# A change to a kernel

A Trainium2 kernel in raw Bass. Each change is traced through the code before it is run; then its result is given, and at the end why.

## The inputs

From the reference program:

~~~python
kernel_name = 'mk_pixart_resid_d2_seqx_r2_3b6e33'
~~~

The reference program's inputs, by name, type and shape:

~~~text
x: float32 [4, 2048, 512]
ctx_1024: float32 [4, 77, 512]
condB_tau: float32 [4]
fside_BxS2_0: float32 [4, 77]
L0_xcond_Wq: float32 [512, 512]
L0_xcond_bq: float32 [512]
L0_xcond_Wk: float32 [512, 512]
L0_xcond_bk: float32 [512]
L0_xcond_Wv: float32 [512, 512]
L0_xcond_bv: float32 [512]
L0_xcond_Wo: float32 [512, 512]
L0_xcond_bo: float32 [512]
L0_ffn_Win: float32 [512, 64]
L0_ffn_bin_: float32 [64]
L0_ffn_W1: float32 [64, 16]
L0_ffn_b1: float32 [64, 16]
L0_ffn_W2: float32 [64, 16]
L0_ffn_b2: float32 [64]
L0_ffn_Wout: float32 [64, 512]
L0_ffn_bout: float32 [512]
L1_xcond_Wq: float32 [512, 512]
L1_xcond_bq: float32 [512]
L1_xcond_Wk: float32 [512, 512]
L1_xcond_bk: float32 [512]
L1_xcond_Wv: float32 [512, 512]
L1_xcond_bv: float32 [512]
L1_xcond_Wo: float32 [512, 512]
L1_xcond_bo: float32 [512]
L1_ffn_ln_w: float32 [512]
L1_ffn_ln_b: float32 [512]
L1_ffn_Wqkv: float32 [1536, 512]
L1_ffn_Wout_l: float32 [512, 512]
L1_ffn_rt_q: float32 [1, 512]
L1_ffn_rt_kv: float32 [1, 512]
L1_ffn_gamma: float32 [512]
L1_ffn_Wq: float32 [512, 512]
L1_ffn_Wkv: float32 [1024, 512]
L1_ffn_Wout_h: float32 [512, 512]
L1_ffn_null_kv: float32 [2, 8, 64]
L1_ffn_null_q: float32 [512]
~~~

## The kernel

This version passes the check below. Parts that the changes do not touch are left out, as marked.

~~~python
import math
from collections import deque
from contextlib import ExitStack
import concourse.bass as bass
from concourse import mybir
ALU = mybir.AluOpType
ACT = mybir.ActivationFunctionType
X = mybir.AxisListType.X
F = mybir.dt.float32
I32 = mybir.dt.int32
R = mybir.dt.float32r
B, S, D = 4, 2048, 512
NK = 77
NQ, NKV = 256, 512
NT = B * S // 128
NB = NT // 4
# ... lines 17 to 26 left out
    def tick(self, ins, name, by=1):
        if name not in self.sem:
            self.sem[name] = self.stack.enter_context(self.nc.semaphore(name))
            self.val[name] = 0
        ins.then_inc(self.sem[name], by)
        self.val[name] += by
        return (name, self.val[name])
    def need(self, eng, *tokens):
        for t in tokens:
            if t is None:
                continue
            if isinstance(t, list):
                self.need(eng, *t)
                continue
            name, v = t
            key = (str(eng.engine), name)
            if self.seen.get(key, 0) < v:
                eng.wait_ge(self.sem[name], v)
                self.seen[key] = v
    def all(self):
        return list(self.val.items())
class Slots:
    def __init__(self, n):
        self.reset(range(n) if isinstance(n, int) else n)
    def reset(self, ids):
        self.ready = deque((k, []) for k in ids)
    def take(self):
        assert self.ready, "taken before it was given back"
        return self.ready.popleft()
    def give(self, k, *toks):
        self.ready.append((k, list(toks)))
class Later:
    def __init__(self):
        self.q, self.turn = (deque(), deque()), 0
    def add(self, gen, which=0):
        self.q[which].append(gen)
        return gen
# ... lines 64 to 75 left out
    def finish(self, gen):
        while gen in self.q[0] or gen in self.q[1]:
            self.one(0 if gen in self.q[0] else 1)
# ... lines 79 to 85 left out
def build(nc, a, out, parts="ABC"):
    PE, V, A, G, SY = nc.tensor, nc.vector, nc.scalar, nc.gpsimd, nc.sync
    with ExitStack() as top:
        fl = Flow(nc, top)
        tick, need = fl.tick, fl.need
        def dram(name, shape):
            return nc.dram_tensor(name, shape, F, kind="Internal").ap()
        X3d = dram("x3_scratch", (B * S, D))
        X2d = dram("x2_scratch", (B * S, D))
        Yd = dram("y_scratch", (B * S, D))
        Vd = dram("v_scratch", (2, B, 16, NK, 33))
        cumd = dram("cum_scratch", (8, S))
# ... lines 98 to 100 left out
        def load(dst, src, name, eng=SY):
            return tick(eng.dma_start(dst, src), name, 16)
        sb = alloc(top)
        ps = top.enter_context(nc.psum_tensor("ps", [128, 8, 512], F))
# ... lines 105 to 109 left out
        cols = sb("cols", [128, 16])
        scol = sb("scol", [128, 2, NT])
        mvx = sb("mvx", [128, NT, 2])
# ... lines 113 to 116 left out
        idx = sb("idx", [128, 24], I32)
        idxs = sb("idxs", [128, 24], I32)
        st = sb("st", [128, 2, 4, 6])
# ... lines 120 to 123 left out
        xn = sb("xn", [128, 3, D])
        Xn = Slots(3)
        On = sb("On", [128, 2, D])
        Ons = Slots(2)
# ... lines 128 to 158 left out
        def turn4(src, t_src, give, dst, w_dst, name, lo=None):
            kt, w = Ts.take()
            need(PE, w, t_src, t_ident)
            for c in range(4):
                m = PE.transpose(ps[:, kt, 128 * c:128 * c + 128], src[:, 128 * c:128 * c + 128], ident[:, :])
            tok = tick(m, "pe." + name)
            give(tok)
            res = ps[:, kt, :].rearrange("p (c n) -> p c n", c=4)
            if lo is None:
                need(A, tok, w_dst)
                te = tick(A.copy(dst, res), "a." + name)
            else:
                need(A, tok, w_dst)
                th = tick(A.copy(dst, res), "a.hi")
                def low():
                    need(V, th, tok, w_dst)
                    te = tick(V.tensor_tensor(lo, res, dst.bitcast(F), ALU.subtract), "v.lo")
                    Ts.give(kt, te)
                    return te
                return low
            Ts.give(kt, te)
            return te
        def mms(outp, pairs, w):
            need(PE, w)
            for i, (l, r) in enumerate(pairs):
                m = PE.matmul(outp, l, r, start=(i == 0), stop=(i == len(pairs) - 1))
            return m
        def mms3(outp, parts, w, first=True, final=True):
            need(PE, w)
            for i, (lh, ll, rh, rl) in enumerate(parts):
                PE.matmul(outp, lh, rh, start=(first and i == 0), stop=False)
                PE.matmul(outp, lh, rl, start=False, stop=False)
                m = PE.matmul(outp, ll, rh, start=False, stop=(final and i == len(parts) - 1))
            return m
        with ExitStack() as pa:
# ... lines 194 to 197 left out
            xT = [sb(f"xT{i}", [128, 2, 4, D], R) for i in (0, 1)]
            OTp = [sb(f"OTp{i}", [128, 2, 4, 128], R) for i in (0, 1)]
            bq = sb("bq", [128, 2, 4])
            bo = sb("bo", [128, D])
            cF = sb("cF", [128, D])
# ... lines 203 to 236 left out
            xslot = {}
            def load_x(L, i):
                k, w = XBs.take()
                need(SY, w, x2_tok.get(i) if L else None)
                xslot[L, i] = k
                t_x[L, i] = load(XB[:, k, :, :], X2[i] if L else xin[i], f"ld.x{k}")
# ... lines 243 to 277 left out
            def setup_kv(L):
# ... lines 279 to 292 left out
                for b in range(B):
# ... lines 294 to 303 left out
                    tok2 = tick(SY.dma_start(Vd[L, b].rearrange("h k e -> k h e"), stage[:, :, :]), "st.V", 16)
# ... lines 305 to 308 left out
            def setup_rest():
                need(V, t_small)
                tok = tick(V.scalar_tensor_tensor(fcol[:, 8:16], fcol[:, 0:8], fcol[:, 24:25], fcol[:, 8:16],
                                                  ALU.mult, ALU.add), "v.setup")
                tok = tick(V.tensor_copy(b2t[:, :], fcol[0:64, 25:26].broadcast_to([64, 128])), "v.setup")
                km, w = Ms.take()
                need(PE, tok, t_small)
                tok = tick(mms(ps[:, km, :], [(b2t[:, :], Wout[0:64, :])], w), "pe.setup")
                need(V, tok)
                tok = tick(V.tensor_tensor(cF[:, :], ps[:, km, :], cF[:, :], ALU.add), "v.setup")
# ... lines 319 to 321 left out
            t_d = tick(V.tensor_scalar(dlt[:, :, :], dlt[:, :, :], 1.0 / math.sqrt(32.0), None, ALU.mult), "v.setup")
# ... lines 323 to 330 left out
            t_f = t_cF = setup_rest()
            QTs.give(1, split_w(Wo, QT[:, 1, :, :], "o", t_wo))
            split_w(Win, zx[:, :].rearrange("p (k m) -> p k m", k=4), "in", t_win)
            KVs = Slots(2)
            kv = {}
            def load_kv(L, b):
# ... lines 337 to 342 left out
                need(SY, w, t_zero, t_V[L])
                for c, i, k0, n, r0, c0 in SEGS:
                    tv = load(VB[k][r0:r0 + n, :, c, c0:c0 + 33],
                              Vd[L, b].rearrange("(g i) k e -> i k g e", i=4)[i, k0:k0 + n], "ld.VB")
# ... lines 347 to 351 left out
            def prep(L, i, row, t_row, proj):
                bk = blks[L, i]
                xb = XB[:, bk.x, :, :]
                k, t_rs = yield from ln_stats(lambda t: xb[:, t, :], lambda t: bk.ready[t])
                yield
                kx, w = XTs.take()
                ready = []
                def ln(t):
                    kn, tn = ln_apply(k, t, xb[:, t, :], t_rs, bk.ready[t])
                    need(G, tn, t_row)
                    ready.append(tick(G.tensor_tensor(xb[:, t, :], xb[:, t, :], row, ALU.add), "g.bias"))
                    return kn, tn
                nxt = ln(0)
                yield
                for t in range(4):
                    kn, tn = nxt
                    nxt = ln(t + 1) if t < 3 else None
# ... lines 369 to 376 stand in the diff
            def qproj(L):
                def go(bk, kx, te):
                    kq, wq_ = QTs.take()
                    for c in range(4):
                        km, w = Ms.take()
                        need(PE, te, t_w["q"])
                        tok = tick(mms3(ps[:, km, :], [(Wq[0][:, k, 128 * c:128 * c + 128],
                                                        Wq[1][:, k, 128 * c:128 * c + 128],
                                                        xT[0][:, kx, k, :], xT[1][:, kx, k, :])
# ... lines 386 to 391 left out
                    bk.q = (kq, tq)
                return go
            def ffn(bk, kx, te):
                ks, w1 = STs.take()
                km, w = Ms.take()
                need(PE, te, t_w["in"])
                tok = tick(mms3(ps[:, km, :], [(Win[0][:, k, :], Win[1][:, k, :], xT[0][:, kx, k, :], xT[1][:, kx, k, :])
# ... lines 399 to 406 left out
                for j in range(9):
                    if j < 8:
                        kh, w = Hs.take()
                        need(A, w)
                        th = tick(A.activation(hh[:, kh, :], sT[:, ks, :], ACT.Relu, bias=fcol[:, 8 + j:9 + j],
                                               scale=fcol[:, j:j + 1]), "a.relu")
                        new = (kh, th)
                    if j:
                        kh, t_h = old
                        need(V, t_h)
                        if j == 1:
                            ta = tick(V.tensor_scalar(acc, hh[:, kh, :], fcol[:, 16:17], None, ALU.mult), "v.acc")
                        else:
                            need(V, ta)
                            ta = tick(V.scalar_tensor_tensor(acc, hh[:, kh, :], fcol[:, 15 + j:16 + j], acc,
                                                             ALU.mult, ALU.add), "v.acc")
# ... lines 423 to 426 left out
                STs.give(ks, th)
                yield
                for t in range(4):
                    km, w = Ms.take()
                    need(PE, ta)
                    tok = tick(mms(ps[:, km, :], [(acc[:, 128 * t:128 * t + 128], Wout[:, :])], w), "pe.wout")
                    need(V, tok, bk.ready[t])
                    x = XB[:, bk.x, t, :]
                    bk.ready[t] = tick(V.tensor_tensor(x, ps[:, km, :], x, ALU.add), "v.x")
                    Ms.give(km, bk.ready[t])
                    yield
                free["acc"] = [tok]
                need(SY, bk.ready)
                x2_tok[bk.i] = tick(SY.dma_start(X2[bk.i], XB[:, bk.x, :, :]), f"st.x2{bk.i % 2}", 16)
# ... lines 441 to 443 left out
            def scores(t, gs):
                L, bk, b = t.L, t.bk, t.b
# ... lines 446 to 451 left out
                kq = bk.q[0]
                for g in gs:
                    kp, w = Ms.take()
                    need(PE, tk)
                    t.tq = tick(mms(ps[:, kp, 0:308], [(QT[:, kq, g, 128 * t.tl:128 * t.tl + 128],
                                                         KB[kb][:, g, :])], w), "pe.S")
# ... lines 458 to 464 left out
                if t.tl == 3:
# ... lines 466 to 468 left out
                tok = tick(V.tensor_reduce(mx[:, t.s, :], sv, X, ALU.max), "v.max")
                need(G, tok)
                t.sub = tick(G.tensor_tensor(sv, sv, last(mx[:, t.s, :], NK), ALU.subtract), "g.sub")
# ... lines 472 to 487 left out
            def pv(t, hf):
                kb, tk, tv = kv[t.L, t.b]
                if hf == 0:
                    t.o, t.wo_ = Ons.take()
# ... lines 492 to 504 left out
                tr = tick(V.reciprocal(rc[:, kr, :], ov[:, :, 32]), "v.rc")
                need(V, tr)
                t.on = tick(V.tensor_tensor(On[:, t.o, 256 * hf:256 * hf + 256].rearrange("p (h d) -> p h d", h=8),
                                            ov[:, :, 0:32], last(rc[:, kr, :], 32), ALU.mult), "v.On")
                Rc.give(kr, t.on)
                Ms.give(km, t.on)
                if hf == 0:
                    return
                free["PT"] = [tok]
                if t.lastkv:
# ... lines 515 to 522 stand in the diff
                    need(PE, w, t.te, t_w["o"])
                km = t.km
                m = mms3(ps[:, km, :], [(OTp[0][:, t.ot, c, :], OTp[1][:, t.ot, c, :], Wo[0][:, c, :], Wo[1][:, c, :])
                                        for c in (2 * part, 2 * part + 1)], None, part == 0, part == 1)
                if part == 0:
                    return
                tok = tick(m, "pe.Wo")
                OTs.give(t.ot, tok)
                bk = t.bk
                x = XB[:, bk.x, t.tl, :]
                need(V, tok, bk.ready[t.tl])
                tx = tick(V.tensor_tensor(x, ps[:, km, :], x, ALU.add), "v.x")
                Ms.give(km, tx)
                if t.L == 0:
                    bk.new[t.tl] = tx
                    if t.tl == 3:
                        bk.ready = bk.new
                    return
                n = 4 * bk.i + t.tl
                need(SY, tx, x3_tok.get(n - 8))
                x3_tok[n] = tick(SY.dma_start(X3d[128 * n:128 * n + 128, :], x), f"st.x3{n % 8}", 16)
                need(V, tx, free.get("sx"))
                tok = tick(V.bn_stats(sx[:, :], x), "v.sx")
                need(V, tok)
                tok = tick(V.bn_aggr(mvx[:, n, :], sx[:, :]), "v.sx")
                need(V, tok)
                tok = tick(V.tensor_scalar(vx[:, n:n + 1], mvx[:, n, 1:2], 1e-5, None, ALU.add), "v.sx")
                free["sx"] = [tok]
                need(G, tok, t_mhalf)
                t.rx = tick(G.tensor_tensor(rsx[:, n:n + 1], vx[:, n:n + 1], mhalf[:, 0:1], ALU.pow), "g.rx")
            def route_scores(t):
                if t.L == 0:
                    return
                n = 4 * t.bk.i + t.tl
                x = XB[:, t.bk.x, t.tl, :]
                need(V, t.rx, free.get("junk"), t_rt)
                ts = tick(V.tensor_scalar(zx[:, :], x, mvx[:, n, 0:1], rsx[:, n:n + 1], ALU.subtract, ALU.mult), "v.s")
                for r in range(2):
                    need(V, ts)
                    ts = tick(V.tensor_tensor_reduce(junk[:, :], zx[:, :], rt[:, r, :], 1.0, 0.0, ALU.mult, ALU.add,
# ... lines 563 to 565 left out
                t.bk.done += [x3_tok[n], ts]
                if t.tl == 3:
                    XBs.give(t.bk.x, *t.bk.done)
            x3_tok = {}
            units = [(L, i) for L in (0, 1) for i in range(NB)]
            for L, i in units:
                bk = blks[L, i] = Blk()
                bk.i, bk.new, bk.done = i, [None] * 4, []
            seq = []
            for L, i in units:
                for tl in range(4):
                    t = Tile()
                    t.L, t.bk, t.tl, t.b = L, blks[L, i], tl, i // 4
                    t.lastkv = tl == 3 and i % 4 == 3
                    seq.append(t)
            bg = Later()
            made, fed = {}, {}
            def queue_prep(L, i):
                if i % 4 == 0:
                    bg.add(load_kv(L, i // 4))
                blks[L, i].x = xslot[L, i]
                blks[L, i].ready = [t_x[L, i]] * 4
                made[L, i] = bg.add(prep(L, i, bo[:, :], t_bo, qproj(L)))
            def free_wkv():
                XBs.give(2, f_kv["k"])
                XBs.give(3, f_kv["v"])
                load_x(0, 2)
# ... lines 593 to 597 left out
            def new_q():
                k, t = wstage.pop()
                for c in range(4):
                    t_w["q"] = split(Wq[0][:, c, :], Wq[1][:, c, :], XB[:, k, c, :], t, ("pe.Q", fl.val["pe.Q"]))
                need(SY, t_w["q"], ("g.bias", fl.val["g.bias"]))
                t_bo[:] = [load(bo[:, :], a["bo1"], "ld.bo")]
                wstage.append((k, load(XB[:, k, :, :], a["wo1"], "ld.wo")))
                yield
# ... lines 606 to 610 left out
            wstage = []
            queue_prep(0, 0)
            bg.finish(made[0, 0])
            bg.add(setup_kv(1), 1)
            made_kv = bg.add(free_wkv(), 1)
            debt = 0.0
            def pieces():
                nonlocal debt
                debt += rate / 7
                while debt >= 1:
# ... lines 621 to 658 stand in the diff
                if p2 is not None:
                    otrans(p2)
                if p1 is not None:
                    ptrans(p1, 0)
                if cur is not None:
# ... lines 664 to 671 stand in the diff
                if p1 is not None:
                    ptrans(p1, 2)
                pieces()
                if p1 is not None:
                    ptrans(p1, 3)
                if p2 is not None:
                    wo(p2, 0)
# ... lines 679 to 685 stand in the diff
                if p1 is not None:
                    pv(p1, 0)
                pieces()
                if p1 is not None:
                    pv(p1, 1)
                if cur is not None:
                    softexp(cur)
                pieces()
                pieces()
                if n == 4 * (NB + 2):
                    assert len(wstage) == 0
            bg.drain()
            done = fl.all()
        for e in (PE, V, A, G, SY):
            need(e, done)
        if "B" not in parts:
            return
        with ExitStack() as pb:
# ... lines 704 to 756 stand in the diff
            Ms.give(km, t_bv)
            km, w = Ms.take()
# ... lines 759 to 765 stand in the diff
            t_bl = tick(V.tensor_scalar(bl[:, 0:4], ps[:, km, 0:4], 0.125, None, ALU.mult), "v.setup2")
# ... lines 767 to 773 stand in the diff
            need(V, tok)
            tok = tick(V.tensor_scalar(comb[:, :], comb[:, :], 1e-5, None, ALU.add), "v.setup2")
            need(G, tok)
            tok = tick(G.tensor_tensor(comb[:, :], comb[:, :], mhalf[:, 0:1].broadcast_to([128, NT]), ALU.pow), "g.comb")
            need(V, tok)
            t_comb = tick(V.tensor_tensor(comb[:, :], comb[:, :], rsx[:, :], ALU.mult), "v.setup2")
            xu = {"read": [], "tail": None}
            vt = {}
            blocks = {}
            def prep_b(bi):
                i = bi % 4
                o = {}
# ... lines 786 to 806 stand in the diff
                kq, wq_ = QUs.take()
# ... lines 808 to 814 stand in the diff
                                           scale=0.125), "a.Q")
                    Ms.give(km, tq)
                    yield
                kk, wk_ = KUs.take()
# ... lines 819 to 825 stand in the diff
                              "a.K")
                    Ms.give(km, tk)
                    yield
                need(G, tk, wk_)
                if i == 0:
                    te1 = tick(G.memset(KU[:, kk, :, 0:64], 0.0), "g.edge")
                else:
                    pk = blocks[bi - 1]["k"]
                    tick(G.tensor_copy(KU[:, pk, :, 576:640], KU[:, kk, :, 64:128]), "g.edge")
                    te1 = tick(G.tensor_copy(KU[:, kk, :, 0:64], KU[:, pk, :, 512:576]), "g.edge")
                    blocks[bi - 1]["tk"].append(te1)
                if i == 3:
                    te1 = tick(G.memset(KU[:, kk, :, 576:640], 0.0), "g.edge")
                o["tk"] = [tk, te1]
                o["q"], o["tq"], o["k"] = kq, tq, kk
                for j in range(5 if i == 3 else 4):
                    M = 128 if j < 4 else 64
# ... lines 843 to 849 stand in the diff
                                              ps[0:M, km, :].rearrange("p (h d) -> p h d", h=8),
                                              bvl[0:M, :].rearrange("p (h d) -> p h d", h=8), ALU.add), "v.V")
                    Ms.give(km, tv)
                    vt[bi // 4, 4 * i + j] = (kv_, tv)
                    yield
                xu["read"] = [tok]
            class W:
                pass
            def scores_b(t, p):
                o = blocks[t.n // 4]
                tl = t.n % 4
                if p == 0:
                    t.s, t.ws = Sws.take()
                w_s = t.ws
                which = 1 if t.n % 16 == 0 else 2 if t.n % 16 == 15 else 0
                ks, w = SPs.take()
                need(PE, w, o["tq"], o["tk"])
                for k in range(2):
                    c = 2 * p + k
                    for h in range(2):
                        m = PE.matmul(ps[:, 2 * ks + h, 256 * k:256 * k + 256],
                                      QU[64 * h:64 * h + 64, o["q"], c, 128 * tl:128 * tl + 128],
                                      KU[64 * h:64 * h + 64, o["k"], c, 128 * tl:128 * tl + 256],
                                      start=True, stop=True)
                t.tq = tick(m, "pe.S")
                need(V, t.tq, w_s, t_wl2)
                tok = tick(V.tensor_tensor(Sw[:, t.s, 1024 * p:1024 * p + 1024].rearrange("p (j n) -> p j n", j=4),
                                           ps[:, 2 * ks:2 * ks + 2, :].rearrange("p b (k n) -> p (b k) n", k=2),
                                           mid(msk[:, which, :], 4), ALU.add), "v.Sadd")
                SPs.give(ks, tok)
                if p == 0:
                    return
                if tl == 3:
                    QUs.give(o["q"], t.tq)
                    KUs.give(o["k"], t.tq)
                sv = Sw[:, t.s, :].rearrange("p (h n) -> p h n", h=8)
                need(V, tok)
                tok = tick(V.tensor_reduce(mw[:, t.s, :], sv, X, ALU.max), "v.max")
                need(G, tok)
                t.sub = tick(G.tensor_tensor(sv, sv, last(mw[:, t.s, :], 256), ALU.subtract), "g.sub")
            def exp_b(t):
                need(A, t.sub)
                t.exp = tick(A.activation(Sw[:, t.s, :], Sw[:, t.s, :], ACT.Exp), "a.exp")
            def ptrans_b(t, q):
                kt, w = Ts.take()
                need(PE, w, t.exp)
                for c in range(4):
                    o = 512 * q + 128 * c
                    m = PE.transpose(ps[:, kt, 128 * c:128 * c + 128], Sw[:, t.s, o:o + 128], ident[:, :])
                tok = tick(m, "pe.PT")
                if q == 3:
                    Sws.give(t.s, tok)
# ... lines 902 to 904 left out
            def pv_b(t, p):
                b, j = t.n // 16, t.n % 16
                v0, v1 = vt[b, j], vt[b, j + 1]
                if p == 0:
                    t.o, t.wo_ = Ons.take()
# ... lines 910 to 912 left out
                for jj in range(4):
                    bank, k = jj % 2, jj // 2
                    pos = 4 * p + 2 * bank + k
                    for ck, v in ((0, v0), (1, v1)):
                        m = PE.matmul(ps[:, km, 65 * jj:65 * jj + 65], PU[:, 2 * pos + ck, :],
                                      VU[:, v[0], 4 * p + jj, :], start=(ck == 0), stop=(ck == 1))
# ... lines 919 to 924 left out
                t.on = tick(V.tensor_tensor(On[:, t.o, 256 * p:256 * p + 256].rearrange("p (h d) -> p h d", h=4),
                                            ov[:, :, 0:64], last(rc[:, kr, 0:4], 64), ALU.mult), "v.On")
                Rc.give(kr, t.on)
                Ms.give(km, t.on)
# ... lines 929 to 931 left out
                VUs.give(v0[0], tok)
                if j == 15:
                    VUs.give(v1[0], tok)
            def wo_b(t, part):
                if part == 0:
                    t.km, w = Ms.take()
                    need(PE, w, t.te, t_wl2)
                km = t.km
                for c in (2 * part, 2 * part + 1):
                    m = PE.matmul(ps[:, km, :], OT[:, t.ot, c, :], Wlo[:, c, :], start=(c == 0), stop=(c == 3))
                if part == 0:
# ... lines 943 to 960 stand in the diff
                need(PE, w, s_tok, t_ident)
                tok = tick(PE.transpose(ps[:, kt, 0:128], scol[:, :, :].rearrange("p r n -> p (r n)"), ident[:, :]), "pe.rt")
                need(V, tok)
                tok = tick(V.tensor_copy(sr[:, :], ps[:, kt, 0:128]), "v.rt")
                Ts.give(kt, tok)
                need(V, tok)
                tok = tick(V.tensor_reduce(rcol[:, 0:1], sr[:, :], X, ALU.max), "v.rt")
                smax, na, M, part, lnv, T, cand, dd, sel = (rcol[:, i:i + 1] for i in (1, 2, 3, 4, 5, 6, 7, 8, 9))
                logk, kcol = cols[:, 4:5], cols[:, 5:6]
# ... lines 970 to 974 left out
                tok = tick(V.tensor_reduce(er[0:1, 0:8], ps[0:1, kt, 0:128].rearrange("o (g i) -> o g i", i=16), X,
# ... lines 976 to 986 left out
                tok2 = tick(V.tensor_scalar(na, logk, -1.0, math.log(S), ALU.mult, ALU.add), "v.rt")
                need(V, tok, tok2)
                yield
                for it in range(1, ITERS):
                    tok = tick(V.tensor_tensor(M, smax, na, ALU.min), "v.rt")
                    need(V, tok)
                    tok = tick(V.tensor_scalar(zr[:, :], sr[:, :], na, M, ALU.min, ALU.subtract), "v.rt")
                    need(A, tok)
                    yield
                    te = tick(A.activation(er[:, :], zr[:, :], ACT.Exp, accum_out=part), "a.rt")
                    yield
                    km, w = Ms.take()
                    need(PE, te, w)
# ... lines 1000 to 1005 left out
                    tok = tick(V.tensor_scalar(na, lnv, M, logk, ALU.add, ALU.subtract), "v.rt")
                    need(V, tok)
                tok = tick(V.tensor_scalar(zr[:, :], sr[:, :], na, None, ALU.subtract), "v.rt")
# ... lines 1009 to 1011 left out
                tok = tick(V.tensor_tensor(zr[:, :], zr[:, :], er[:, :], ALU.subtract), "v.rt")
# ... lines 1013 to 1018 left out
                for bit in range(29, -1, -1):
# ... lines 1020 to 1022 left out
                    tok = tick(V.tensor_scalar(zr[:, :], sr[:, :], cand, 0.0, ALU.is_ge, ALU.add, accum_out=part), "v.rt")
                    tok2 = tick(V.tensor_tensor(dd, cand, T, ALU.subtract), "v.rt")
# ... lines 1025 to 1032 left out
                    tok = tick(V.scalar_tensor_tensor(T, dd, sel, T, ALU.mult, ALU.add), "v.rt")
                need(V, tok)
                tok = tick(V.tensor_scalar(zr[:, :], sr[:, :], T, 0.0, ALU.is_gt, ALU.add, accum_out=rcol[:, 10:11]), "v.rt")
                tok = tick(V.tensor_scalar(er[:, :], sr[:, :], T, 0.0, ALU.is_equal, ALU.add, accum_out=rcol[:, 11:12]),
# ... lines 1037 to 1043 left out
                tok = tick(V.tensor_scalar(rcol[:, 12:13], ps[:, km, 0:1], -1.0, kcol, ALU.mult, ALU.add), "v.rt")
                need(V, tok)
                tok = tick(V.tensor_tensor(rcol[:, 13:14], rcol[:, 12:13], ps[:, km, 1:2], ALU.subtract), "v.rt")
                Ms.give(km, tok)
                yield
                t1 = tick(V.memset(cb[:, 128:256], 1.0), "v.rt")
                need(V, t1)
                tok = tick(V.tensor_tensor_scan(cb[:, 0:128], cb[:, 128:256], er[:, :], 0.0, ALU.mult, ALU.add), "v.rt")
                need(V, tok)
                tok = tick(V.tensor_scalar(cb[:, 0:128], cb[:, 0:128], rcol[:, 13:14], None, ALU.is_le), "v.rt")
                need(V, tok)
                tok = tick(V.tensor_tensor(er[:, :], er[:, :], cb[:, 0:128], ALU.mult), "v.rt")
# ... lines 1056 to 1058 left out
                tok = tick(V.tensor_tensor_scan(cb[:, 0:128], cb[:, 128:256], er[:, :], 0.0, ALU.mult, ALU.add), "v.rt")
                t1 = tick(V.tensor_scalar(zr[:, :], sr[:, :], -1.0, 1.0, ALU.mult, ALU.add), "v.rt")
# ... lines 1061 to 1065 left out
                tok = tick(PE.matmul(ps[:, km, 0:1], tri[:, :], cb[:, 127:128], start=True, stop=True), "pe.rt")
                need(V, tok)
                tok = tick(V.tensor_scalar(er[:, :], cb[:, 0:128], ps[:, km, 0:1], None, ALU.add), "v.rt")
                Ms.give(km, tok)
                need(SY, tok, tf)
                tick(SY.dma_start(cumd.rearrange("g (i n) -> (g i) n", i=16), er[:, :]), "st.rt", 16)
                t_f = tick(SY.dma_start(fd.rearrange("(p n) o -> p (n o)", n=128), zr[:, :]), "st.rt", 16)
                need(SY, t_f, tok)
                yield
                tb = []
# ... lines 1076 to 1093 stand in the diff
                    tok = tick(V.tensor_scalar(idxf[:, c0:c1], idxf[:, c0:c1], float(B * S * r), None, ALU.add), "v.idx")
                    need(V, tok)
                    tok = tick(V.tensor_copy(idxs[:, c0:c1], idxf[:, c0:c1]), "v.idx")
# ... lines 1097 to 1103 stand in the diff
            bg.drain()
            made = {1: bg.add(prep_b(1))}
            tiles = []
            for n in range(NT):
# ... lines 1108 to 1128 stand in the diff
                    p2.te = turn4(On[:, p2.o, :], p2.on, lambda tok: Ons.give(p2.o, tok), OT[:, p2.ot, :, :], w, "OT")
# ... lines 1130 to 1135 stand in the diff
                rt_.piece()
                if p1 is not None:
                    ptrans_b(p1, 1)
                bg.piece()
                rt_.piece()
                if p1 is not None:
                    ptrans_b(p1, 2)
                if p2 is not None:
                    wo_b(p2, 0)
                if p1 is not None:
                    ptrans_b(p1, 3)
                if p2 is not None:
                    wo_b(p2, 1)
                bg.piece()
                rt_.piece()
                if p1 is not None:
                    pv_b(p1, 0)
                bg.piece()
                rt_.piece()
                if p1 is not None:
                    pv_b(p1, 1)
                if cur is not None:
                    exp_b(cur)
                bg.piece()
                rt_.piece()
            bg.drain()
            rt_.drain()
            done = fl.all()
        for e in (PE, V, A, G, SY):
# ... lines 1165 to 1167 left out
        with ExitStack() as pc:
            sb = alloc(pc)
            OT = sb("OTh", [128, 2, 4, 128])
# ... lines 1171 to 1176 left out
            XH = sb("XH", [128, 6, D])
# ... lines 1178 to 1197 left out
            Bs, XHs, PHs, PTs, Qt, O2s, SHs, OHs = (Slots(2), Slots(6), Slots(3), Slots(2), Slots(2), Slots(2), Slots(3),
                                                    Slots(2))
# ... lines 1200 to 1215 left out
            def prep_c(b):
# ... lines 1217 to 1244 left out
                t_rs = tick(G.tensor_tensor(rsh[:, :], rsh[:, :], mhalf[:, 0:6], ALU.pow), "g.rstd")
# ... lines 1246 to 1264 left out
                for j, (kx, tg) in enumerate(slots):
                    kn, w = Xn.take()
                    need(V, w, t_n, tg)
                    tn = tick(V.tensor_scalar(xn[:, kn, :], XH[:, kx, :], ss[:, k, j:j + 1], None, ALU.mult), "v.rms")
                    XHs.give(kx, tn)
                    te = turn4(xn[:, kn, :], tn, lambda tok, kn=kn: Xn.give(kn, tok),
# ... lines 1271 to 1389 left out
            def out_c(g):
                o, k = hb[g.b], hb[g.b]["k"]
                ot, w = OTs.take()
                te = turn4(On[:, g.o, :], g.on, lambda tok: Ons.give(g.o, tok), OT[:, ot, :, :], w, "OT")
# ... lines 1394 to 1399 left out
                th = tick(V.scalar_tensor_tensor(oh[:, ko, :], ps[:, km, :], fg[:, k, g.qt:g.qt + 1], yg[:, k, g.qt, :],
# ... lines 1401 to 1410 left out
            bg = Later()
            bg.add(prep_c(0))
            bg.drain()
            made = {}
# ... lines 1415 to 1452 left out
def layout(inp, np):
# ... lines 1454 to 1457 left out
    for L in (0, 1):
# ... lines 1459 to 1485 left out
    cols = np.zeros((128, 16), np.float32)
# ... lines 1487 to 1525 left out
~~~

## The check

Each version is built for the chip and then run in the instruction-level simulator with its race detector on. The run must end, and the outputs must be finite and agree with the reference within bounds. A version can fail by a data race, a semaphore race, a deadlock, NaN or inf, wrong values, a read of memory that it has not written, or a refusal by the build. The simulator fills memory that was never written with NaN and refuses most reads of bytes that still belong to an earlier tile. The race detector takes semaphore waits and drains, with what follows from them, as order. Queue order serves between TensorE's matmuls and transposes, except in the row-tile case below; on another engine it does not order a compute instruction's write after an earlier compute instruction's read, whatever the distance. It also counts as data races, when nothing orders them, two engines on one PSUM bank and 32-partition quadrant, reads included; two matmuls from different row tiles of one tiling mode into one bank and quadrant; and two Pool instructions in which different Q7 cores both read or both write the same 16 partitions, the cores being counted from each operand's start partition. A wait on an engine's compute instruction covers its earlier compute instructions. Most reads of SBUF or PSUM bytes last written under another tensor's name are refused, padding included.

## Change 1, to the kernel above

~~~diff
--- before.py
+++ after.py
@@ -369,8 +369,8 @@
                     low = turn4(xn[:, kn, :], tn, lambda tok, kn=kn: Xn.give(kn, tok),
                                 xT[0][:, kx, :, 128 * t:128 * t + 128], w, "xT",
                                 xT[1][:, kx, :, 128 * t:128 * t + 128])
-                    yield
                     te = low()
+                    yield
                 bk.ready = ready
                 yield
                 yield from proj(bk, kx, te)
@@ -515,8 +515,8 @@
                     KVs.give(kb, tok, t.tq)
             def otrans(t):
                 t.ot, w = OTs.take()
-                t.low = turn4(On[:, t.o, :], t.on, lambda tok: Ons.give(t.o, tok), OTp[0][:, t.ot, :, :], w, "OT",
-                              OTp[1][:, t.ot, :, :])
+                t.te = turn4(On[:, t.o, :], t.on, lambda tok: Ons.give(t.o, tok), OTp[0][:, t.ot, :, :], w, "OT",
+                             OTp[1][:, t.ot, :, :])()
             def wo(t, part):
                 if part == 0:
                     t.km, w = Ms.take()
@@ -621,38 +621,35 @@
                     debt -= 1
                     bg.piece()
             for n in range(len(seq) + 3):
-                rate = 9.5 if n < 4 * (NB + 1) else 4.5
+                rate = 8.5 if n < 4 * (NB + 1) else 3.5
                 cur = seq[n] if n < len(seq) else None
                 p1 = seq[n - 1] if 1 <= n <= len(seq) else None
                 p2 = seq[n - 2] if 2 <= n < len(seq) + 2 else None
                 if n >= 3:
                     route_scores(seq[n - 3])
                 if cur is not None:
+                    L, i = cur.L, cur.bk.i
                     if cur.tl == 0:
-                        L, i = cur.L, cur.bk.i
                         bg.finish(made[L, i])
-                        if (L, i) == (0, 1):
-                            bg.finish(made_kv)
-                        if (L, i - 2) in fed:
-                            bg.finish(fed[L, i - 2])
-                        if L == 1 and i < 2:
-                            bg.finish(fed[0, NB - 2 + i])
-                        if (L, i) == (0, NB - 2):
+                        if (L, i) == (0, NB - 1):
+                            bg.finish(fed[NB - 3])
+                            load_x(1, 0)
+                            bg.add(new_q())
+                        elif (L, i) == (1, 0):
+                            bg.finish(fed[NB - 2])
+                            load_x(1, 1)
+                        if n // 4 + 1 < len(units):
+                            queue_prep(*units[n // 4 + 1])
+                    elif cur.tl == 2 and L == 0 and 1 <= i <= NB - 2:
+                        bg.finish(made_kv if i == 1 else fed[i - 2])
+                        if i < NB - 2:
+                            load_x(0, i + 2)
+                        else:
                             k, w = XBs.take()
                             need(SY, w)
                             wstage.append((k, load(XB[:, k, :, :], a["wq1"], "ld.wq")))
-                        elif (L, i) == (0, NB - 1):
-                            load_x(1, 0)
-                            bg.add(new_q())
-                        elif L == 0 and i:
-                            load_x(0, i + 2)
-                        elif L == 1 and i == 0:
-                            load_x(1, 1)
-                        elif L == 1 and i + 1 < NB and i >= 1 and (1, i + 1) not in xslot:
-                            load_x(1, i + 1)
-                        nxt = units[n // 4 + 1] if n // 4 + 1 < len(units) else None
-                        if nxt:
-                            queue_prep(*nxt)
+                    elif cur.tl == 3 and L == 1 and i + 2 < NB:
+                        load_x(1, i + 2)
                     scores(cur, (0,))
                 if cur is not None:
                     scores(cur, (1,))
@@ -664,8 +661,6 @@
                     scores(cur, (2,))
                 if p1 is not None:
                     ptrans(p1, 1)
-                if p2 is not None:
-                    p2.te = p2.low()
                 if cur is not None:
                     scores(cur, (3,))
                 pieces()
@@ -679,7 +674,7 @@
                     wo(p2, 1)
                     if p2.L == 0 and p2.tl == 3:
                         i = p2.bk.i
-                        fed[0, i] = bg.add(prep(0, i, cF[:, :], t_cF, ffn), 1)
+                        fed[i] = bg.add(prep(0, i, cF[:, :], t_cF, ffn), 1)
                         if i == NB - 1:
                             new_o()
                 pieces()
@@ -704,53 +699,62 @@
             sb = alloc(pb)
             OT = sb("OT", [128, 2, 4, 128])
             Ts, Ms = Slots((4, 5)), Slots((6, 7))
-            Wl = sb("Wl", [128, 4, 3 * D])
+            Wl = [sb(f"Wl{i}", [128, 4, 3 * D], R) for i in (0, 1)]
+            xU = [sb(f"xU{i}", [128, 4, 576], R) for i in (0, 1)]
             Wlo = sb("Wlo", [128, 4, D])
             bl = sb("bl", [128, 8])
             bvl = sb("bvl", [128, D])
             msk = sb("msk", [128, 3, 256])
             nulq = sb("nulq", [128, D])
             lnwb = sb("lnwb", [128, 8])
-            XL = sb("XL", [128, 12, D])
-            xU = sb("xU", [128, 4, 576])
-            QU = sb("QU", [128, 3, 4, D])
-            KU = sb("KU", [128, 3, 4, 640])
-            VU = sb("VU", [128, 12, 8, 65])
+            XL = sb("XL", [128, 6, D])
+            XY = sb("XY", [128, 3, D])
+            QU = sb("QU", [128, 2, 4, D])
+            KU = sb("KU", [128, 2, 4, 640])
+            VU = sb("VU", [128, 11, 8, 65])
             Sw = sb("Sw", [128, 2, 2048])
             PU = sb("PU", [128, 16, 128])
             mw = sb("mw", [128, 2, 8])
             yo = sb("yo", [128, 2, D])
             route = sb("route", [128, 4, 128])
             sr, zr, er = route[:, 0, :], route[:, 1, :], route[:, 2, :]
-            junk2 = route[:, :, :].rearrange("p a b -> p (a b)").bitcast(mybir.dt.uint8)
+            Jk = route[:, :, :].rearrange("p a b -> p (a b)").bitcast(mybir.dt.uint8)[:, 0:512]
             rcol = sb("rcol", [128, 16])
             comb = sb("comb", [128, NT])
             idxf = sb("idxf", [128, 24])
-            cb = sb("cb", [128, S])
-            QUs, KUs, VUs, Sws, SPs, Yos = Slots(3), Slots(3), Slots(12), Slots(2), Slots(2), Slots(2)
+            cb = sb("cb", [128, 512])
+            idx4 = sb("idx4", [128, 24, 4])
+            QUs, KUs, VUs, Sws, SPs, Yos = Slots(2), Slots(2), Slots(11), Slots(2), Slots(2), Slots(2)
             free = {"PU": []}
-            load(Wl[:, :, :], a["wqkv"], "ld.wl")
+            raw = [t[:, :, :, :].rearrange("p s c n -> p (s c n)")[:, o:o + 3 * D] for t in (QU, KU)
+                   for o in (0, 3 * D)]
+            t_raw = [load(raw[k], a["wqkv"][:, k, :], f"ld.raw{k}", A) for k in range(4)]
+            for k in (0, 1):
+                QUs.take()
+                KUs.take()
             load(lnwb[:, :], a["lnwb"], "ld.wl")
             t_wl = load(grp[:, :], a["c_grp"], "ld.wl")
+            xt = {}
+            xy, xyfree = {}, {}
+            def load_xl(n, *w):
+                need(SY, *w)
+                xt[n] = load(XL[:, n % 6, :], X3d[128 * n:128 * n + 128, :], f"ld.xl{n % 6}")
+            def load_xy(n):
+                need(SY, xyfree.get(n - 3))
+                xy[n] = load(XY[:, n % 3, :], X3d[128 * n:128 * n + 128, :], f"ld.xy{n % 3}")
+            for n in range(6):
+                load_xl(n)
             load(Wlo[:, :, :], a["wlo"], "ld.wl2")
             load(msk[:, :, :], a["c_mask"], "ld.wl2")
             load(tri[:, :], a["c_tri"], "ld.wl2")
             t_wl2 = load(nulq[:, :], a["nulq"], "ld.wl2")
-            xt = {}
-            xlfree = {}
-            def load_xl(n):
-                k = n % 12
-                need(SY, xlfree.get(n - 12))
-                xt[n] = load(XL[:, k, :], X3d[128 * n:128 * n + 128, :], f"ld.xl{k}")
-            for n in range(8):
-                load_xl(n)
             tz = tick(V.memset(VU[:, :, :, :], 1.0), "v.setup2")
             need(V, t_wl)
             for k in range(4):
                 tl_ = tick(V.tensor_copy(Sw[:, 0, 128 * k:128 * k + 128], lnwb[:, 4 + k:5 + k].broadcast_to([128, 128])), "v.setup2")
             km, w = Ms.take()
-            need(PE, tl_, t_wl)
-            tok = tick(mms(ps[:, km, :], [(Sw[:, 0, 128 * k:128 * k + 128], Wl[:, k, 2 * D:3 * D]) for k in range(4)], w),
+            need(PE, tl_, t_wl, t_raw)
+            tok = tick(mms(ps[:, km, :], [(Sw[:, 0, 128 * k:128 * k + 128], raw[k][:, 2 * D:3 * D]) for k in range(4)], w),
                        "pe.setup2")
             need(V, tok)
             t_bv = tick(V.tensor_copy(bvl[:, :], ps[:, km, :]), "v.setup2")
@@ -759,7 +763,7 @@
             need(PE, w)
             for c in range(8):
                 for k in range(4):
-                    m = PE.matmul(ps[:, km, c:c + 1], Wl[:, k, 128 * c:128 * c + 128], lnwb[:, 4 + k:5 + k],
+                    m = PE.matmul(ps[:, km, c:c + 1], raw[k][:, 128 * c:128 * c + 128], lnwb[:, 4 + k:5 + k],
                                   start=(k == 0), stop=(k == 3))
             tok = tick(m, "pe.setup2")
             need(V, tok)
@@ -767,7 +771,14 @@
             t_bl = tick(V.tensor_copy(bl[:, 4:8], ps[:, km, 4:8]), "v.setup2")
             Ms.give(km, t_bl)
             for k in range(4):
-                t_wls = tick(V.tensor_scalar(Wl[:, k, :], Wl[:, k, :], lnwb[:, k:k + 1], None, ALU.mult), "v.setup2")
+                need(A, t_raw, t_wl)
+                th = tick(A.mul(Wl[0][:, k, :], raw[k], lnwb[:, k:k + 1]), "a.setup2")
+                need(V, t_raw, th)
+                t_wls = tick(V.scalar_tensor_tensor(Wl[1][:, k, :], raw[k], lnwb[:, k:k + 1],
+                                                    Wl[0][:, k, :].bitcast(F), ALU.mult, ALU.subtract), "v.setup2")
+            for k in (0, 1):
+                QUs.give(k, t_wls, tok)
+                KUs.give(k, t_wls, tok)
             tok = tick(V.tensor_tensor(comb[:, :], rsx[:, :], rsx[:, :], ALU.mult), "v.setup2")
             need(V, tok)
             tok = tick(V.tensor_tensor(comb[:, :], comb[:, :], mvx[:, :, 1], ALU.mult), "v.setup2")
@@ -786,21 +797,27 @@
                 blocks[bi] = o
                 need(G, xu["read"], xu["tail"])
                 if i == 0:
-                    t_tail = tick(G.memset(xU[:, :, 0:64], 0.0), "g.tail")
+                    for x in xU:
+                        t_tail = tick(G.memset(x[:, :, 0:64].bitcast(F), 0.0), "g.tail")
                 else:
-                    t_tail = tick(G.tensor_copy(xU[:, :, 0:64], xU[:, :, 512:576]), "g.tail")
+                    for x in xU:
+                        t_tail = tick(G.tensor_copy(x[:, :, 0:64], x[:, :, 512:576]), "g.tail")
                 def ln(n):
                     kn, w = Xn.take()
                     need(V, w, t_comb, xt[n])
-                    return kn, tick(V.tensor_scalar(xn[:, kn, :], XL[:, n % 12, :], mvx[:, n, 0:1], comb[:, n:n + 1],
-                                                    ALU.subtract, ALU.mult), "v.lnapply")
+                    tn = tick(V.tensor_scalar(xn[:, kn, :], XL[:, n % 6, :], mvx[:, n, 0:1], comb[:, n:n + 1],
+                                              ALU.subtract, ALU.mult), "v.lnapply")
+                    if n + 6 < NT:
+                        load_xl(n + 6, tn)
+                    return kn, tn
                 nxt = ln(4 * bi)
                 yield
                 for t in range(4):
                     kn, tn = nxt
                     nxt = ln(4 * bi + t + 1) if t < 3 else None
                     te = turn4(xn[:, kn, :], tn, lambda tok, kn=kn: Xn.give(kn, tok),
-                               xU[:, :, 64 + 128 * t:192 + 128 * t], [t_tail] + xu["read"], "xT")
+                               xU[0][:, :, 64 + 128 * t:192 + 128 * t], [t_tail] + xu["read"], "xT",
+                               xU[1][:, :, 64 + 128 * t:192 + 128 * t])()
                     yield
                 xu["tail"] = te
                 yield
@@ -808,7 +825,9 @@
                 for c in range(4):
                     km, w = Ms.take()
                     need(PE, te, t_wls)
-                    tok = tick(mms(ps[:, km, :], [(Wl[:, k, 128 * c:128 * c + 128], xU[:, k, 64:576])
+                    tok = tick(mms3(ps[:, km, :], [(Wl[0][:, k, 128 * c:128 * c + 128],
+                                                    Wl[1][:, k, 128 * c:128 * c + 128],
+                                                    xU[0][:, k, 64:576], xU[1][:, k, 64:576])
                                                    for k in range(4)], w), "pe.Q")
                     need(A, tok, wq_, t_bl)
                     tq = tick(A.activation(QU[:, kq, c, :], ps[:, km, :], ACT.Identity, bias=bl[:, c:c + 1],
@@ -819,7 +838,9 @@
                 for c in range(4):
                     km, w = Ms.take()
                     need(PE, w)
-                    tok = tick(mms(ps[:, km, :], [(Wl[:, k, D + 128 * c:D + 128 * c + 128], xU[:, k, 64:576])
+                    tok = tick(mms3(ps[:, km, :], [(Wl[0][:, k, D + 128 * c:D + 128 * c + 128],
+                                                    Wl[1][:, k, D + 128 * c:D + 128 * c + 128],
+                                                    xU[0][:, k, 64:576], xU[1][:, k, 64:576])
                                                    for k in range(4)], w), "pe.K")
                     need(A, tok, wk_)
                     tk = tick(A.activation(KU[:, kk, c, 64:576], ps[:, km, :], ACT.Identity, bias=bl[:, 4 + c:5 + c]),
@@ -843,7 +864,8 @@
                     kv_, wv_ = VUs.take()
                     km, w = Ms.take()
                     need(PE, te, t_tail)
-                    tok = tick(mms(ps[0:M, km, :], [(xU[:, k, 128 * j:128 * j + M], Wl[:, k, 2 * D:3 * D])
+                    tok = tick(mms3(ps[0:M, km, :], [(xU[0][:, k, 128 * j:128 * j + M], xU[1][:, k, 128 * j:128 * j + M],
+                                                      Wl[0][:, k, 2 * D:3 * D], Wl[1][:, k, 2 * D:3 * D])
                                                      for k in range(4)], w), "pe.V")
                     need(V, tok, wv_, t_bv, tz)
                     tv = tick(V.tensor_tensor(VU[0:M, kv_, :, 0:64],
@@ -943,18 +965,18 @@
                     return
                 tok = tick(m, "pe.Wo")
                 OTs.give(t.ot, tok)
-                x = XL[:, t.n % 12, :]
-                need(V, tok)
+                x = XY[:, t.n % 3, :]
+                need(V, tok, xy[t.n])
                 ty = tick(V.tensor_tensor(x, ps[:, km, :], x, ALU.add), "v.y")
                 Ms.give(km, ty)
                 need(SY, ty)
-                t_st = tick(SY.dma_start(Yd[128 * t.n:128 * t.n + 128, :], x), f"st.y{t.n % 12}", 16)
+                t_st = tick(SY.dma_start(Yd[128 * t.n:128 * t.n + 128, :], x), f"st.y{t.n % 3}", 16)
                 ko, w = Yos.take()
                 need(G, ty, w, t_wl2)
                 to = tick(G.tensor_tensor(yo[:, ko, :], x, nulq[:, :], ALU.add), "g.yo")
                 need(SY, to)
                 Yos.give(ko, tick(SY.dma_start(out[128 * t.n:128 * t.n + 128, :], yo[:, ko, :]), f"st.o{ko}", 16))
-                xlfree[t.n] = [t_st, to]
+                xyfree[t.n] = [t_st, to]
             idx_tok = {}
             def routing():
                 kt, w = Ts.take()
@@ -1076,18 +1098,24 @@
                 for g in range(8):
                     r, b = g // 4, g % 4
                     need(SY, tb)
-                    tl_ = load(cb[:, :], cumd[g:g + 1, :].broadcast_to([128, S]), "ld.cb")
-                    yield
-                    for j in range((2, 4)[r]):
-                        c = (2 * b + j) if r == 0 else (8 + 4 * b + j)
-                        need(V, tl_)
-                        tok = tick(V.tensor_scalar(Jk, cb[:, :], cols[:, j:j + 1], 0.0, ALU.is_le, ALU.add,
-                                                   accum_out=idxf[:, c:c + 1]), "v.idx")
+                    for q in range(4):
+                        need(SY, tb)
+                        tl_ = load(cb[:, :], cumd[g:g + 1, 512 * q:512 * q + 512].broadcast_to([128, 512]), "ld.cb")
+                        yield
+                        yield
+                        for j in range((2, 4)[r]):
+                            c = (2 * b + j) if r == 0 else (8 + 4 * b + j)
+                            need(V, tl_)
+                            tok = tick(V.tensor_scalar(Jk, cb[:, :], cols[:, j:j + 1], 0.0, ALU.is_le, ALU.add,
+                                                       accum_out=idx4[:, c, q:q + 1]), "v.idx")
+                            need(V, tok)
+                            if j % 2:
+                                yield
                         tb = [tok]
-                        need(V, tok)
-                        yield
                     c0 = 2 * b if r == 0 else 8 + 4 * b
                     c1 = c0 + (2, 4)[r]
+                    tok = tick(V.tensor_reduce(idxf[:, c0:c1], idx4[:, c0:c1, :], X, ALU.add), "v.idx")
+                    need(V, tok)
                     tok = tick(V.tensor_scalar(idxf[:, c0:c1], idxf[:, c0:c1], float(S * b), None, ALU.add), "v.idx")
                     need(V, tok)
                     tick(V.tensor_copy(idx[:, c0:c1], idxf[:, c0:c1]), "v.idx")
@@ -1097,7 +1125,6 @@
                     tb.append(tok)
                     idx_tok[0] = tok
                     yield
-            Jk = junk2
             bg, rt_ = Later(), Later()
             rt_.add(routing())
             bg.add(prep_b(0))
@@ -1108,21 +1135,14 @@
                 t = W()
                 t.n = n
                 tiles.append(t)
-            for n in range(8, 9):
-                load_xl(n)
             for n in range(NT + 2):
                 cur = tiles[n] if n < NT else None
                 p1 = tiles[n - 1] if 1 <= n <= NT else None
                 p2 = tiles[n - 2] if n >= 2 else None
                 if cur is not None:
-                    if n % 4 == 2:
-                        bi = (n + 2) // 4
-                        if bi < NB:
-                            bg.finish(made[bi])
-                        if bi + 1 < NB:
-                            made[bi + 1] = bg.add(prep_b(bi + 1))
-                    if n + 9 < NT:
-                        load_xl(n + 9)
+                    if n % 4 == 3 and n // 4 + 1 < NB:
+                        bg.finish(made[n // 4 + 1])
+                    load_xy(n)
                     scores_b(cur, 0)
                 if p2 is not None:
                     p2.ot, w = OTs.take()
@@ -1130,6 +1150,8 @@
                 rt_.piece()
                 if cur is not None:
                     scores_b(cur, 1)
+                    if n % 4 == 3 and n // 4 + 2 < NB:
+                        made[n // 4 + 2] = bg.add(prep_b(n // 4 + 2))
                 if p1 is not None:
                     ptrans_b(p1, 0)
                 bg.piece()
~~~

### Trace

1. Hunks in order.
- `prep`: `te = low()` moves ahead of the `yield`; touches Ts banks, `xT`.
- `otrans`: the low half runs at once, and the later `p2.te = p2.low()` goes.
- Main loop: rates 8.5/3.5, new places for `load_x`, `finish`, `queue_prep`; key `fed[i]`. Touches XB slots.
- Part B allocations: `Wl`, `xU` become hi/lo pairs in R; `XL` 12→6, new `XY` of 3, `QU`/`KU` 3→2, `VU` 12→11, `cb` 2048→512 columns, new `idx4`, `Jk`.
- Part B setup: `wqkv` staged in `QU`/`KU` as `raw`, then split.
- `prep_b`: paired tails, `turn4(...)()`, `mms3` for Q, K, V, XL refill in `ln`.
- `wo_b`: reads `XY`, sems `st.y{n%3}`.
- Routing: `cb` in four quarters, then a reduce.
- B loop: `finish` at n%4==3, `load_xy(n)`, next prep after `scores_b(cur, 1)`.

2. Low half at once. In `turn4`, A waits on `tok`, `low` makes V wait on `th, tok, w_dst`, and `Ts.give(kt, te)` follows. A and V read the bank one after the other, and the next PE transpose waits on V, which covered A. `wo` waits on `t.te`, set in `otrans` of the same iteration. Closed.

3. XB slots, layer 0. Does a `take` find a slot? Wk and Wv hold 2 and 3; `free_wkv` returns both and takes one for x2. At (0,1) tl 2, `finish(made_kv)` then `load_x(0,3)`. At (0,i) tl 2, `fed[i-2]`, added at (0,i-1) tl 1, is finished; i-1, i, i+1 are live, so the fourth slot is free. At (0,14) tl 2 it takes wq. At (0,15) tl 0 `fed[13]` frees one for (1,0); at (1,0) tl 0 `fed[14]` frees one for (1,1). `new_o()` at (1,0) tl 1 should free the wo slot for (1,2) at tl 3; its body is left out.

4. Layer 1. (1,1) tl 3 is n=71. Tile (1,0,3) is seq 67 and its `route_scores` runs at n=70, with `XBs.give`. A slot exists even if `fed[15]` still runs. `fed[15]` is no longer forced, and `load_x(1,15)` at (1,13) tl 3, n=119, uses `x2_tok.get(15)`. From n=65 to 119 there are roughly 200 background pieces, ample if `Later` shares its turn; `one` is left out. Each `queue_prep(1,i+1)` follows the load at (1,i-1) tl 3.

5. `queue_prep(0,2)` at n=4 reads `xslot[0,2]`, written by `free_wkv`. Is that run by then? `finish(made_kv)` now comes at n=6. Iterations 0 to 3 give about 29 pieces, shared by `prep(0,1)` and `setup_kv(1)`. `prep(0,1)` takes about thirteen, leaving about sixteen for `setup_kv(1)`, whose yields are left out. Not decidable from print; a residual risk of a build-time KeyError.

6. Space in part B. Changes in bytes: Wl +24576, xU +9216, XL −12288, XY +6144, QU −8192, KU −10240, VU −2080, cb −6144, idx4 +384; net +1376. New part B sum: OT 4096, Wl 49152, xU 18432, Wlo 8192, bl 32, bvl 2048, msk 3072, nulq 2048, lnwb 32, XL 12288, XY 6144, QU 16384, KU 20480, VU 22880, Sw 16384, PU 8192, mw 64, yo 4096, route 2048, rcol 64, comb 256, idxf 96, cb 2048, idx4 384 = 198912. Printed outer tensors add 11712, making 210624, against about 208 KiB (the Trainium skill, SBUF page). About 2,200 bytes remain for ident, tri, grp, rsx and small ones, whose shapes are left out. Tight, not shown to overflow.

7. Raw staging. `raw` slices end at 3072 of 4096 (QU) and of 5120 (KU). The A-queue loads follow A's `need(e, done)`. PE waits `t_raw`; A waits `t_raw, t_wl`; V waits `th`. Slots come back with `t_wls, tok`, where `tok` is still the last bl matmul; the last `t_wls` followed the last `th`. The first A writes wait on `wq_` and `wk_`, and G on `wk_`. V computes raw·w − hi, the right remainder. Closed.

8. xU. G waits on `xu["read"]` and `xu["tail"]`; the latter is V's low token, after A's hi. Hi and low writes carry `t_tail`, the later of two G instructions, which covers both. PE waits `te`, and `t_tail` before V projections. The batch-start memset goes through `bitcast(F)` into an R tensor; zero has the same bits either way. Whether the builder objects to an F write feeding an R matmul, the Trainium skill does not say. Columns 0:64 are written before any j=0 read.

9. `XL`. `ln(n)` issues `load_xl(n + 6, tn)`: tile 0 refills slot 0 with tile 6, tile 57 loads 63, tile 58 loads none. Each sem has one load in flight and its only reader is waited for. Closed.

10. `XY`. At n=3 `xyfree[0]` exists, since `wo_b` of tile 0 ran in iteration 2; at n=63 it needs tile 60, run at 62. It holds the store and the G read. V waits `xy[t.n]`. Closed.

11. QU/KU with two slots. Block 0 is returned inside `scores_b(cur, 1)` at n=3, then prep 2 is added; block 1 holds the other. Tile 3 reads KU 384:640, and prep 1 was finished just before it, filling 576:640. G's edge writes touch columns that tiles 0 to 2 never read. At block 3 the memset fills them. Closed.

12. VU with 11. At n=4m+3, block m+1 is complete: 4m+8 allocated, 4m+2 returned, 6 live, the fifth tile of a batch not counted. Even with the next four allocated early plus the fifth tile of a batch, the V pieces come after about 14 others at 5 per iteration, by which time three or more were returned; at most about 9. Closed.

13. Routing. `Jk` is now 512 bytes, exactly `sr`; `zr`, still read by `st.rt`, is apart. `sr` is no longer needed, and V's wait on `ld.cb` follows SY's waits on V. Each quarter load waits `tb`; `idx4[:, c, q]` gets four counts and their sum equals the old count. All `idx4` entries of c0:c1 are written before the reduce, with `need(V, tok)` between. Closed.

14. Wo, Q, K, V matmuls in R: K and Q move 512 columns, V has stationary width 128 or 64 and writes one bank. `mms3` starts once and stops once, with hi·hi, hi·lo, lo·hi in matching order. Ms is taken and returned within a piece. Closed.

15. Weighing. No race or slot failure appears in printed lines, and every wait names an instruction emitted earlier, so no cycle forms. What remains is the tight space, the `xslot[0,2]` timing and the F-typed memset, none shown to fail. The riskiest new access is writing `QU`/`KU` over `raw`, closed by `QUs.give(k, t_wls, tok)`. Forecast: it passes.

Verdict before the run: it passes the check (chance of passing: 77 in 100).

### Result

The version passed the check.

## Why change 1 passed

A near version failed with a semaphore race:

~~~text
SemaphoreRace: PE (I-21108) waits for semaphore $168 ld.wl2 >= 16, which can be met by Activation (I-21083) (incremented it to 16) and also by SP (I-21096) (incremented it to 80): on hardware the wait may pass after either.
~~~

From that version to this one:

~~~diff
--- before.py
+++ after.py
@@ -729,5 +729,5 @@
             raw = [t[:, :, :, :].rearrange("p s c n -> p (s c n)")[:, o:o + 3 * D] for t in (QU, KU)
                    for o in (0, 3 * D)]
-            t_raw = [load(raw[k], a["wqkv"][:, k, :], f"ld.wl{k}", A) for k in range(4)]
+            t_raw = [load(raw[k], a["wqkv"][:, k, :], f"ld.raw{k}", A) for k in range(4)]
             for k in (0, 1):
                 QUs.take()
~~~

The place where the change could most easily break is the name of a semaphore. In `load`, the name picks the semaphore, and `tick` returns the running total. The setup uses `load(..., "ld.wl2")` on SY for `Wlo`, `msk`, `tri` and `nulq`. The four raw loads go out on A under `f"ld.raw{k}"`, so each has its own semaphore with one DMA. `need(PE, tl_, t_wl, t_raw)` can then be met only by the load it means.

The near version had `f"ld.wl{k}"`, which for k = 2 is `ld.wl2`. The Activation load brings it to 16 and the four SP loads add 64, giving the 80 in the message. The two queues have no order between them at that point. On a chip, SP increments could meet PE's wait for 16 while `raw[2]` had not landed (not run there). The message shows the rule: a wait that an increment it did not count can also meet is a race when that increment is ordered neither after the wait nor after the counted increments. The Trainium skill's DMA page supports it: two DMAs in flight on one semaphore can fill each other's count.

`ld.wl` also collects two loads, but both are on SY and `t_wl` asks for their full 32. The slots come back with `QUs.give(k, t_wls, tok)` and `KUs.give(k, t_wls, tok)`, so later Q and K writes follow the last reads of `raw`.

The trace in hindsight. The forecast was right. Step 7 came nearest: it closed the data order around `raw`, but never compared the load names with `ld.wl2`, the risk that the near version shows.

Step 14 is false in "Wo, Q, K, V matmuls in R": `wo_b` multiplies plain `OT` by `Wlo`, one `PE.matmul` each; in part B only Q, K and V use `mms3`. Step 11 is false in "G's edge writes touch columns that tiles 0 to 2 never read": true of 576:640, but tile 0 reads 0:64, guarded by `o["tk"]`.

Steps 3 to 6 leaned on left-out bodies, shapes or piece counts. The pass settles the space, `xslot[0,2]` and `bitcast(F)` memset doubts for this build. The trace named no fault.

To carry over. When a change adds DMA loads on another queue under a formatted semaphore name, expand the name for every index and compare it with the literal names already in use. A wait for a partial total on a name shared by two unordered queues is a semaphore race unless the increments it did not count are ordered after the wait or after the ones it counted.
